# A change to a kernel

A Trainium2 kernel in raw Bass. Each change is traced through the code before it is run; then its result is given, and at the end why.

## The inputs

From the reference program:

~~~python
kernel_name = 'mk_cond_seq_d2_seqx_r8_4e81e3'
~~~

The reference program's inputs, by name, type and shape:

~~~text
x: float32 [2, 512, 144]
cond_1152: float32 [2, 144]
L0_cond_w_adaln: float32 [144, 864]
L0_cond_b_adaln: float32 [864]
L0_cond_w_qkv: float32 [144, 432]
L0_cond_b_qkv: float32 [432]
L0_cond_w_proj: float32 [144, 144]
L0_cond_b_proj: float32 [144]
L0_cond_w_gate: float32 [144, 4]
L0_cond_w1: float32 [4, 144, 576]
L0_cond_b1: float32 [4, 576]
L0_cond_w2: float32 [4, 576, 144]
L0_cond_b2: float32 [4, 144]
L1_cond_w_qkv: float32 [144, 432]
L1_cond_b_qkv: float32 [432]
L1_cond_w_proj: float32 [144, 144]
L1_cond_b_proj: float32 [144]
L1_cond_w_fc1: float32 [144, 576]
L1_cond_b_fc1: float32 [576]
L1_cond_w_fc2: float32 [576, 144]
L1_cond_b_fc2: float32 [144]
L1_cond_w_ada: float32 [144, 864]
L1_cond_b_ada: float32 [864]
~~~

## The kernel

This version passes the check below. Parts that the changes do not touch are left out, as marked.

~~~python
from contextlib import ExitStack
import concourse.bass as bass
from concourse import mybir
F32 = mybir.dt.float32
BF16 = mybir.dt.bfloat16
I32 = mybir.dt.int32
ALU = mybir.AluOpType
ACT = mybir.ActivationFunctionType
AX = mybir.AxisListType
P = 128
B, N, C = 2, 512, 144
NT = N // P
NH, HD = 16, 9
CR = C - P
E, HID = 4, 4 * C
CH = E * HID // P
E2 = E // 2
CHH = CH // 2
CH1 = -(-HID // P)
QKV = 3 + NT // 2
L = 2
EPS = 1e-6
SCALE = HD ** -0.5
PARTS = 3
PAIRS = PARTS * PARTS * HD
MROW = 96
MPARTS = 2
SROWS = MROW + MPARTS
G = 4
HG = NH // G
UNIT_LEAD = 6
OW = 32
STACK = {0: ((0, 2), (16, 1), (32, 0)), 1: ((49, 1), (65, 0)), 2: ((82, 0),)}
BIAS_ROWS = (48, 81, 98)
ROWS = 99
MASK1, MASK2 = 49, 82
WCOLS = {}
_at = 0
for _name, _n in (("qkv0", 3 * C), ("proj0", C), ("gate", E), ("w1", E * HID),
                  ("qkv1", 3 * C), ("proj1", C), ("fc1", HID)):
    WCOLS[_name] = (_at, _n)
    _at += _n
WN = _at
def schedule():
    s = [("ada", 0, 0), ("ln", 0, 0), ("ada", 0, 1), ("ada", 0, 2), ("turn", 0, 0, "a"), ("ln", 0, 1),
         ("qkv", 0, 0, 0, QKV), ("turn", 0, 1, "a"), ("ada", 1, 0), ("ada", 1, 1), ("qkv", 0, 1, 0, QKV), ("ada", 1, 2)]
    s += [("max", 0, u) for u in range(UNIT_LEAD)]
    for l in range(L):
        n0 = B * l
        after = {(4, 3): [("osplit", l, 0)], (5, 0): [("turn", l, 0, "a")], (5, 2): [("proj", l, 0), ("ln", l, 2)],
                 (7, 0): [("turn", l, 0, "b")]}
        if l == 0:
            after[7, 1] = [("gate", 0)]
        else:
            after[0, 3] = [("turn", l, 1, "a")]
            after[1, 0] = [("qkv", l, 1, 0, 1)]
            after[1, 1] = [("qkv", l, 1, 1, 2)]
            after[1, 2] = [("qkv", l, 1, 2, 3)]
            after[1, 3] = [("qkv", l, 1, 3, QKV)]
        for g in range(B * HG):
            for k in range(NT):
                s += [("slot", n0, g, k)] + after.get((g, k), [])
        s += [("tail", n0, 0)]
        if l == 0:
            s += [("tail", n0, 1), ("tail", n0, 2), ("osplit", l, 1), ("fc1", 0, 0, 0, CHH),
                  ("turn", l, 1, "a"), ("fc2", 0, 0, 0, 0, NT), ("proj", l, 1), ("ln", l, 3), ("fc2", 0, 0, 1, 0, NT),
                  ("fc1", 0, 1, 0, CHH), ("turn", l, 1, "b"), ("fc2", 0, 1, 0, 0, NT), ("gate", 1), ("fc2", 0, 1, 1, 0, NT),
                  ("ln", 1, 0), ("fc1", 1, 0, 0, CHH), ("turn", 1, 0, "a"), ("fc2", 1, 0, 0, 0, NT), ("qkv", 1, 0, 0, QKV),
                  ("fc2", 1, 0, 1, 0, NT)]
            s += [("fc1", 1, 1, 0, 5), ("max", B, 0), ("fc1", 1, 1, 5, 7), ("max", B, 1), ("fc1", 1, 1, 7, CHH)]
            for j in range(2 * NT):
                s += [("max", B, 2 + j // 2, j % 2 * NT // 2, (j % 2 + 1) * NT // 2),
                      ("fc2", 1, 1, j // NT, j % NT, j % NT + 1)]
            s += [("ln", 1, 1)]
            s += [("max", B, u) for u in range(6, UNIT_LEAD)]
        else:
            s += [("tail", n0, 1), ("tail", n0, 2), ("osplit", l, 1), ("mlp1", 0, 0, 0, 3), ("turn", l, 1, "a"),
                  ("proj", l, 1), ("ln", l, 3), ("mlp1", 0, 0, 3, CH1), ("mlp2", 0), ("turn", l, 1, "b"), ("mlp1", 1, 0, 0, CH1), ("mlp2", 1)]
    return s
SCHED = schedule()
LATE0, LATE1 = 10, 6
PIECES = (((0, G), (G, NH)), tuple((h, h + G) for h in range(0, NH, G)))
PIECES_AT = (((0, 1), (0, 3), (1, 1), (1, 3)), ((2, 0), (2, 1), (2, 3), (3, 1)))
def pieces_after(stage):
    if stage[0] == "qkv" and stage[2] == 0 and stage[4] == QKV:
        return [(B * stage[1], piece) for piece in range(len(PIECES[0]))]
    if stage[0] == "slot" and stage[2:] in PIECES_AT[stage[1] // B]:
        return [(stage[1] + 1, PIECES_AT[stage[1] // B].index(stage[2:]))]
    return []
def unit_of(stage):
    u = stage[2] if stage[0] == "max" else NT * stage[2] + stage[3] + UNIT_LEAD if stage[0] == "slot" else None
    return u if u is not None and u < B * NH else None
def tiles_of(stage):
    return stage[3:5] if stage[0] == "max" and len(stage) > 3 else (0, NT)
def turns_pair(stage):
    if stage[0] not in ("max", "slot") or tiles_of(stage)[1] < NT:
        return None
    u = stage[2] if stage[0] == "max" else NT * stage[2] + stage[3] + UNIT_LEAD
    return (NH * stage[1] + u) // 2 - 1 if u % 2 == 0 and 2 <= u <= B * NH else None
def finishes(stage):
    if stage[0] == "slot" and stage[2]:
        return stage[2] - 1, stage[3]
    if stage[0] == "tail":
        return B * HG - 1, stage[2]
    return None, None
def banks_used(stage):
    kind, s, t = stage[0], 0, 0
    if kind == "ada":
        t = B if stage[1:] == (0, 0) else 1
    elif kind == "turn":
        t = 2
    elif kind == "qkv":
        t = stage[4] - stage[3]
    elif kind == "proj":
        s = NT // 2
    elif kind == "gate":
        s = 1
    elif kind in ("fc1", "mlp1"):
        t = stage[4] - stage[3]
    elif kind == "fc2":
        s = stage[5] - stage[4]
    elif kind == "mlp2":
        s = NT
    if kind == "slot":
        t += G
    u = unit_of(stage)
    if u is not None:
        s += tiles_of(stage)[1] - tiles_of(stage)[0]
    if turns_pair(stage) is not None:
        t += 1
    if finishes(stage)[1] == 2:
        s += 1
    return s, t
S_AT, T_AT = [0], [0]
for _stage in SCHED:
    _s, _t = banks_used(_stage)
    S_AT.append(S_AT[-1] + _s)
    T_AT.append(T_AT[-1] + _t)
WHERE = {}
for _i, _stage in enumerate(SCHED):
    WHERE[_stage] = _i
PAIR_STAGE = [i for i, stage in enumerate(SCHED) if turns_pair(stage) is not None]
def pair_turned(pair):
    return T_AT[PAIR_STAGE[pair] + 1]
def tile_used(i):
    _, l, b, buf = SCHED[i]
    if buf == "b":
        return max(j for j, s in enumerate(SCHED)
                   if j > i and (s[:2] == ("fc1" if l == 0 else "mlp1", b)))
    first = min(j for j, s in enumerate(SCHED) if j > i and s[0] in ("qkv", "proj"))
    return max(j for j, s in enumerate(SCHED) if s[:3] == SCHED[first][:3])
BACK_STAGE = [i for i, stage in enumerate(SCHED) if finishes(stage)[1] == 2]
def turned_back(gn):
    return S_AT[BACK_STAGE[gn] + 1]
def scores_ended(n):
    n0, b = n - n % B, n % B
    return T_AT[WHERE[("slot", n0, HG * (b + 1) - 1, NT - 1)]] + G
def hidden_parts(e):
    lo, parts = (e % E2) * HID, []
    while lo < (e % E2 + 1) * HID:
        hi = min((lo // P + 1) * P, (e % E2 + 1) * HID)
        parts.append((lo // P, lo % P, lo % P + hi - lo))
        lo = hi
    return parts
def added_before(i):
    same = [j for j in range(i) if SCHED[j][0] == "fc2" and SCHED[j][1] == SCHED[i][1] and
            SCHED[j][4] < SCHED[i][5] and SCHED[i][4] < SCHED[j][5]]
    return same[-1] + 1 if same else i
def turned_at(i):
    kind, b = SCHED[i][0], SCHED[i][2 if SCHED[i][0] in ("qkv", "proj") else 1]
    buf = "a" if kind in ("qkv", "proj") else "b"
    return T_AT[max(j for j in range(i) if SCHED[j][0] == "turn" and SCHED[j][2:] == (b, buf)) + 1]
def hidden_made(i, c):
    for j in range(i - 1, -1, -1):
        if SCHED[j][0] in ("fc1", "mlp1") and SCHED[j][3] <= c < SCHED[j][4]:
            return T_AT[j] + c - SCHED[j][3] + 1
def build(nc, t, out):
    ctx = ExitStack()
    with ctx:
        def sb(name, shape, dt=F32):
            return ctx.enter_context(nc.sbuf_tensor(name, shape, dt))
        def sem(name):
            return ctx.enter_context(nc.semaphore(name))
        banks = [ctx.enter_context(nc.psum_tensor(f"bank{i}", [P, 512], F32)) for i in range(8)]
        S_BANKS, T_BANKS, O_BANKS = banks[0:3], banks[3:6], banks[6:8]
        NS, NTB = len(S_BANKS), len(T_BANKS)
        qk_dram = nc.dram_tensor("qk_parts", (B * L, 2, PARTS, HD * NH, N), BF16, kind="Internal").ap()
        mod_dram = nc.dram_tensor("modulation", (L, 3, B, 2, C), F32, kind="Internal").ap()
# ... lines 189 to 193 left out
        before = sb("before", [P, E, E])
# ... lines 195 to 201 left out
        wfc1 = sb("wfc1", [P, HID])
        wfc2 = sb("wfc2", [P, CH1, C])
        wstk = sb("wstk", [ROWS, WN], BF16)
        b2bc = sb("b2bc", [P, E, C])
# ... lines 206 to 231 left out
        rec = sb("rec", [P, NT, G])
        big = sb("big", [P, CHH * N])
        hmid = big[:, :].rearrange("p (c n) -> p c n", n=N)
        wraw = big[0:ROWS, 0:WN]
        qkf, qkp = [], []
        for place in (prob, prob, prob, big):
            qkf.append(place[:, 0:3 * N].rearrange("p (c n) -> p c n", c=3))
            qkp.append(place[:, 3 * N:3 * N + 9 * N // 2].bitcast(BF16)
                       .rearrange("p (c i n) -> p c i n", c=3, i=PARTS))
        stats = sb("stats", [P, B, NT, 6])
# ... lines 242 to 261 left out
        ld_raw = [sem("ld_raw0"), sem("ld_raw1")]
        ld_w = [sem(f"ld_w{l}") for l in range(L)]
        c_ready = sem("c_ready")
        buf_ready = sem("buf_ready")
        v_ready = [sem(f"v_ready{b}") for b in range(B)]
        s_full, s_free = sem("s_full"), sem("s_free")
        t_full, t_free = sem("t_full"), sem("t_free")
        silu_exp = sem("silu_exp")
        silu_done = sem("silu_done")
        mod_out = sem("mod_out")
        mod_in = [[sem(f"mod_in{l}{part}") for part in range(3)] for l in range(L)]
        w_split = sem("w_split")
        w_ready = sem("w_ready")
        pool_step = sem("pool_step")
# ... lines 276 to 289 left out
        dve_step = sem("dve_step")
# ... lines 291 to 293 left out
        def _(sp):
            def row(v):
                return v.rearrange("(a n) -> a n", a=1)
# ... lines 297 to 307 left out
            late = [(mod_in[l][part], mod[l][:, :, 2 * part:2 * part + 2, :], mod_dram[l, part].partition_broadcast(P))
                    for l, part in ((0, 1), (0, 2))]
            late += [(ld_w[0], wproj[0][:, :], t["L0_cond_w_proj"][0:P]), (ld_w[0], wgate[:, :], t["L0_cond_w_gate"][0:P])]
            late += [(ld_w[0], w1[:, e * HID:(e + 1) * HID], t["L0_cond_w1"][e, 0:P, :]) for e in range(E)]
            for k in range(0, CH, CH // 3):
                late.append((ld_w[0], w2[:, k * C:(k + CH // 3) * C].rearrange("p (k c) -> p k c", c=C),
                             w2f[:, k:k + CH // 3, :]))
            late += [(ld_w[0], b2bc[:, :, :], t["L0_cond_b2"].partition_broadcast(P)),
                     (ld_w[1], wqkv[1][:, :], t["L1_cond_w_qkv"][0:P]),
                     (ld_w[1], wproj[1][:, :], t["L1_cond_w_proj"][0:P]),
                     (ld_w[1], wfc1[:, :], t["L1_cond_w_fc1"][0:P]),
                     (ld_w[1], wfc2[:, 0:full, :], t["L1_cond_w_fc2"][0:full * P].rearrange("(k p) c -> p k c", p=P)),
                     (ld_w[1], wfc2[0:HID - full * P, full, :], t["L1_cond_w_fc2"][full * P:HID]),
                     (ld_w[1], bfc2[:, :], t["L1_cond_b_fc2"].partition_broadcast(P))]
            late += [(mod_in[1][part], mod[1][:, :, 2 * part:2 * part + 2, :], mod_dram[1, part].partition_broadcast(P))
                     for part in range(3)]
            assert len(late) == LATE0 + LATE1 + 3 * L - 1
            for i, stage in enumerate(SCHED):
                if stage[0] == "qkv":
# ... lines 327 to 373 left out
        def _(pool):
            G_ = nc.gpsimd
            sources = {"qkv0": ("L0_cond_w_qkv", "L0_cond_b_qkv"), "proj0": ("L0_cond_w_proj", "L0_cond_b_proj"),
                       "gate": ("L0_cond_w_gate", None), "w1": ("L0_cond_w1", "L0_cond_b1"),
                       "qkv1": ("L1_cond_w_qkv", "L1_cond_b_qkv"), "proj1": ("L1_cond_w_proj", "L1_cond_b_proj"),
                       "fc1": ("L1_cond_w_fc1", "L1_cond_b_fc1")}
            def load_raw(name):
                done = ld_raw[name != "qkv0"]
# ... lines 382 to 397 left out
            def link(ins):
                step[0] += 1
                ins.then_inc(pool_step, 1)
                pool.wait_ge(pool_step, step[0])
            def split_weights(a, n):
                raw, stk = wraw[:, a:a + n], wstk[:, a:a + n]
                link(G_.tensor_copy(stk, raw))
                link(G_.tensor_scalar(stk, stk, mask1[0:ROWS, 0:1], 0.0, ALU.mult, ALU.add))
                link(G_.tensor_tensor(raw, raw, stk, ALU.add))
                link(G_.tensor_copy(stk, raw))
                link(G_.tensor_scalar(stk, stk, mask2[0:ROWS, 0:1], 0.0, ALU.mult, ALU.add))
                return G_.tensor_tensor(stk, raw, stk, ALU.add)
# ... lines 410 to 425 left out
            pool.wait_ge(ld_raw[0], 16 * 6)
            split_weights(*WCOLS["qkv0"]).then_inc(w_split, 1)
            pool.wait_ge(w_split, 1)
            pair_of_ones = 0x3F803F80
            for b in range(B):
# ... lines 431 to 441 left out
            pool.wait_ge(ld_raw[1], 16 * (5 * 3 + 3 * E + 5 * 3))
            for k, (name, last) in enumerate((("proj0", "gate"), ("w1", "w1"), ("qkv1", "fc1"))):
                a = WCOLS[name][0]
                split_weights(a, sum(WCOLS[last]) - a).then_inc(w_split, 1)
        @block.vector
        def _(dve):
            V = nc.vector
            step = [0]
            def link(ins):
                step[0] += 1
                ins.then_inc(dve_step, 1)
                dve.wait_ge(dve_step, step[0])
            def take(at):
                dve.wait_ge(s_full, at + 1)
                return S_BANKS[at % NS]
            turn_stages = [i for i, stage in enumerate(SCHED) if stage[0] == "turn"]
            prepared = [0]
            def natural_free():
                if prepared[0]:
                    dve.wait_ge(t_full, T_AT[turn_stages[prepared[0] - 1] + 1])
                prepared[0] += 1
            def split_stack(src):
                col = {part: [r for rows in STACK.values() for r, q in rows if q == part] for part in range(PARTS)}
                at = {part: [stN[:, :, r:r + CR] for r in rows] for part, rows in col.items()}
                yield V.tensor_copy(at[0][0], src)
                V.tensor_copy(at[0][1], at[0][0]).then_inc(main_ready, 1)
                V.tensor_copy(at[0][2], at[0][0])
                yield V.tensor_tensor(rest[:, :, :], src, at[0][0], ALU.subtract)
                yield V.tensor_copy(at[1][0], rest[:, :, :])
                yield V.tensor_copy(at[1][1], at[1][0])
                V.tensor_tensor(at[2][0], rest[:, :, :], at[1][0], ALU.subtract).then_inc(nat_ready, 1)
            def heads_innermost(l):
                a = WCOLS[f"qkv{l}"][0]
                for src, dst in ((wqkv[l][:, :], wqk[l][:, :]), (wstk[:, a:a + 3 * C], wqk_stk[l][:, :])):
                    for w in range(2):
                        ins = V.tensor_copy(dst[:, w * P:(w + 1) * P].rearrange("p (d h) -> p d h", h=NH),
                                      src[:, w * C:(w + 1) * C].rearrange("p (h d) -> p d h", d=HD)[:, 0:HD - 1, :])
                    ins = V.tensor_copy(dst[:, 2 * P:2 * C], src[:, HD - 1:2 * C:HD])
                ins.then_inc(w_ready, 1)
# ... lines 481 to 490 left out
                def centre(tiles):
                    for k in tiles:
                        ins = V.scalar_tensor_tensor(hN[:, k, :], x[:, b, k, :], mv[:, b, k, 0:1],
                                                     mod[l][:, b, scale, :], ALU.subtract, ALU.mult)
                    return ins
# ... lines 496 to 501 left out
                        centre([newton])
                    yield V.tensor_tensor(nw[:, bs, 0, :], r, r, ALU.mult)
                    if amid and newton == 1:
                        centre([3])
                    yield V.scalar_tensor_tensor(nw[:, bs, 1, :], nw[:, bs, 0, :], -0.5, var[:, bs, :],
                                                 ALU.mult, ALU.mult)
                    yield V.scalar_tensor_tensor(r, nw[:, bs, 1, :], 1.5, r, ALU.add, ALU.mult)
                if not amid:
                    dve.wait_ge(t_free, T_AT[WHERE[("ada", 0, 0)] + 1])
                    yield centre(range(NT))
                yield from norm_end(l, b, shift)
            def norm_end(l, b, shift):
                for k in range(NT):
                    ins = V.scalar_tensor_tensor(hN[:, k, :], hN[:, k, :], rs[:, b, k:k + 1], mod[l][:, b, shift, :],
                                                 ALU.mult, ALU.add)
                yield ins
                yield from split_stack(hN[:, :, P:C])
            def norm_again(l, b, shift, scale):
                natural_free()
                for k in range(NT):
                    ins = V.scalar_tensor_tensor(hN[:, k, :], x[:, b, k, :], mv[:, b, k, 0:1], mod[l][:, b, scale, :],
                                                 ALU.subtract, ALU.mult)
                yield ins
                yield from norm_end(l, b, shift)
            waiting = []
            def advance():
                while waiting:
                    gen, last = waiting[0]
                    if last is not None:
                        dve.wait_ge(dve_step, last)
                    ins = next(gen, None)
                    if ins is not None:
                        step[0] += 1
                        ins.then_inc(dve_step, 1)
                        waiting[0] = (gen, step[0])
                        return
                    waiting.pop(0)
            def finish():
                while waiting:
                    advance()
            def run(gen):
                finish()
                waiting.append((gen, None))
                finish()
            def split_max_first(pair, s_at):
                if pair >= 2:
                    dve.wait_ge(t_full, pair_turned(pair - 2))
                dve.wait_ge(s_free, s_at)
                V.tensor_copy(mpart[:, pair % 2, 0, :], nmax[:, pair % 2, :]).then_inc(m_first, 1)
            def split_max_second(pair):
                dve.wait_ge(m_first, pair + 1)
                V.tensor_tensor(mpart[:, pair % 2, 1, :], nmax[:, pair % 2, :], mpart[:, pair % 2, 0, :],
                                ALU.subtract).then_inc(m_split, 1)
            def gate_rows(l, b, gate, tiles):
                return mod[l][:, b, gate, :].unsqueeze(1).to_broadcast([P, tiles, C])
            def split_chunk(n, c, copied):
                rows = (P, P, 2 * NH)[c]
                f, q = qkf[n][0:rows, c, :], qkp[n]
                dve.wait_ge(t_free, copied)
                yield V.tensor_tensor(f, f, q[0:rows, c, 0, :], ALU.subtract)
                yield V.tensor_copy(q[0:rows, c, 1, :], f)
                V.tensor_tensor(q[0:rows, c, 2, :], f, q[0:rows, c, 1, :], ALU.subtract).then_inc(qk_split, 1)
            def add_experts(b):
                yield V.tensor_tensor(y[:, :, :], y[:, :, :], gate_rows(0, b, 5, NT), ALU.mult)
                yield V.tensor_tensor(x[:, b], x[:, b], y[:, :, :], ALU.add)
            def add_mlp(b):
                yield V.tensor_tensor(y[:, :, :], y[:, :, :], gate_rows(1, b, 5, NT), ALU.mult)
                V.tensor_tensor(x[:, b], x[:, b], y[:, :, :], ALU.add).then_inc(x_ready, 1)
            for r in BIAS_ROWS:
                V.memset(stN[:, :, r:r + 1], 1.0)
            V.memset(ones[:, :], 1.0)
            V.memset(siluBr[:, :, :], 1.0)
            link(V.memset(Va[0][:, :, :, :], 0.0))
            V.memset(Va[0][:, :, :, HD:HD + 1], 1.0).then_inc(v_ready[0], 1)
            for i, stage in enumerate(SCHED):
                kind, s_at = stage[0], S_AT[i]
                if kind == "ada":
                    if stage[1:] == (0, 0):
                        dve.wait_ge(silu_exp, 2)
                        V.tensor_scalar(ex[:, :], ex[:, :], 1.0, None, ALU.add)
                        link(V.tensor_scalar(exr[:, :], exr[:, :], 1.0, None, ALU.add))
                        V.reciprocal(ex[:, :], ex[:, :])
                        link(V.reciprocal(exr[:, :], exr[:, :]))
                        V.tensor_tensor(cT[:, :], cT[:, :], ex[:, :], ALU.mult)
                        link(V.tensor_tensor(cTr[:, :], cTr[:, :], exr[:, :], ALU.mult))
                        for b in range(B):
                            V.tensor_scalar(siluB[:, b, :], ones[:, :], cT[:, b:b + 1], None, ALU.mult)
                            ins = V.tensor_scalar(siluBr[0:CR, b, :], ones[0:CR, :], cTr[:, b:b + 1], None, ALU.mult)
                        ins.then_inc(silu_done, 1)
                elif kind == "ln":
                    _, l, which = stage
                    b = which % B
                    for part in range(3):
                        if l or which >= B and part:
                            dve.wait_ge(mod_in[l][part], 16)
                    at = 3 * (which // B)
                    if stage == ("ln", 0, 0):
                        for c in range(B):
                            dve.wait_ge(ld_x[c], 16)
                        waiting.append((norm(slice(0, B), l, b, at, at + 1, amid=False), None))
                    elif stage == ("ln", 0, 1):
                        waiting.append((norm_again(l, b, at, at + 1), None))
                    else:
                        waiting.append((norm(slice(b, b + 1), l, b, at, at + 1), None))
                elif kind == "turn":
                    finish()
                    if prepared[0] == 1:
                        dve.wait_ge(ld_qkv, 16)
                        dve.wait_ge(w_split, 1)
                        heads_innermost(0)
                elif kind == "qkv":
                    _, l, b, first, last = stage
                    n = B * l + b
                    chunks = [c for c in range(3) if first <= c < last]
                    if n == B * L - 1:
                        for c in chunks:
                            waiting.append((split_chunk(n, c, T_AT[i] + c - first + 1), None))
                        continue
                    finish()
                    steps = [split_chunk(n, c, T_AT[i] + c + 1) for c in chunks]
                    made = [0] * 3
                    for part in range(PARTS):
                        for c in chunks:
                            if part:
                                dve.wait_ge(dve_step, made[c])
                            ins = next(steps[c], None)
                            if ins is not None:
                                step[0] += 1
                                ins.then_inc(dve_step, 1)
                                made[c] = step[0]
                elif kind == "osplit":
                    _, l, b = stage
                    finish()
                    natural_free()
                    run(split_stack(oN[b][:, :, P:C]))
                elif kind == "proj":
                    _, l, b = stage
                    dve.wait_ge(mod_in[l][1], 16)
                    for k in range(NT // 2):
                        bank = take(s_at + k)
                        V.tensor_tensor(attn[:, 2 * k:2 * k + 2, :], bank[:, 0:2 * C].rearrange("p (t c) -> p t c", t=2),
                                        gate_rows(l, b, 2, 2), ALU.mult).then_inc(s_free, 1)
                    dve.wait_ge(s_free, s_at + NT // 2)
                    link(V.tensor_tensor(x[:, b], x[:, b], attn[:, :, :], ALU.add))
                elif kind == "gate":
                    b = stage[1]
                    bank = take(s_at)
                    V.tensor_copy(lg[:, :, :], bank[:, 0:NT * E].rearrange("p (t e) -> p t e", e=E)).then_inc(s_free, 1)
                    dve.wait_ge(s_free, s_at + 1)
                    me = lg[:, :, :].unsqueeze(3).to_broadcast([P, NT, E, E])
                    other = lg[:, :, :].unsqueeze(2).to_broadcast([P, NT, E, E])
                    V.tensor_tensor(cmp[:, 0], other, me, ALU.is_gt)
                    V.tensor_tensor(cmp[:, 1], other, me, ALU.is_equal)
                    link(V.tensor_reduce(gmax[:, :], lg[:, :, :], AX.X, ALU.max))
                    V.tensor_tensor(lg[:, :, :], lg[:, :, :], gmax[:, :].unsqueeze(2).to_broadcast([P, NT, E]),
                                    ALU.subtract).then_inc(logit_ready, 1)
                    early = before[:, :, :].unsqueeze(1).to_broadcast([P, NT, E, E])
                    link(V.tensor_tensor(cmp[:, 1], cmp[:, 1], early, ALU.mult))
                    link(V.tensor_tensor(cmp[:, 0], cmp[:, 0], cmp[:, 1], ALU.add))
                    link(V.tensor_reduce(rank[:, :, :], cmp[:, 0], AX.X, ALU.add))
                    dve.wait_ge(gate_exp, b + 1)
                    link(V.scalar_tensor_tensor(gex[:, :, :], rank[:, :, :], 2.0, gex[:, :, :], ALU.is_lt, ALU.mult))
                    link(V.tensor_reduce(gsum[:, :], gex[:, :, :], AX.X, ALU.add))
                    link(V.reciprocal(gsum[:, :], gsum[:, :]))
                    V.tensor_tensor(cw[b][:, :, :], gex[:, :, :], gsum[:, :].unsqueeze(2).to_broadcast([P, NT, E]),
                                    ALU.mult).then_inc(cw_ready, 1)
                elif stage == ("fc1", 0, 1, 0, CHH):
                    dve.wait_ge(ld_w[1], 16 * LATE1)
                    dve.wait_ge(w_split, 4)
                    heads_innermost(1)
                elif kind == "fc2":
                    _, b, half, e2, lo, hi = stage
                    if half == 0 and e2 == 0 and lo == 0:
                        dve.wait_ge(cw_ready, b + 1)
                        dve.wait_ge(ld_w[0], 16 * LATE0)
                        finish()
                        for e in range(E):
                            for k in range(NT):
                                if e == 0:
                                    ins = V.tensor_scalar(y[:, k, :], b2bc[:, 0, :], cw[b][:, k, 0:1], None, ALU.mult)
                                else:
                                    ins = V.scalar_tensor_tensor(y[:, k, :], b2bc[:, e, :], cw[b][:, k, e:e + 1],
                                                                 y[:, k, :], ALU.mult, ALU.add)
                            link(ins)
                    e = E2 * half + e2
                    dve.wait_ge(s_free, S_AT[added_before(i)])
                    for k in range(lo, hi):
                        bank = take(s_at + k - lo)
                        V.scalar_tensor_tensor(y[:, k, :], bank[:, 0:C], cw[b][:, k, e:e + 1], y[:, k, :],
                                               ALU.mult, ALU.add).then_inc(s_free, 1)
                        for _ in range(3):
                            advance()
                    dve.wait_ge(s_free, S_AT[i + 1])
                    if half and e2 and hi == NT:
                        waiting.append((add_experts(b), None))
                elif kind == "mlp2":
                    b = stage[1]
                    if b:
                        finish()
                        dve.wait_ge(x_ready, b)
                    for k in range(NT):
                        bank = take(s_at + k)
                        V.tensor_tensor(y[:, k, :], bank[:, 0:C], bfc2[:, :], ALU.add).then_inc(s_free, 1)
                        if b < B - 1:
                            for _ in range(4):
                                advance()
                        elif k % 2:
                            pair = slice(k - 1, k + 1)
                            dve.wait_ge(s_free, s_at + k + 1)
                            link(V.tensor_tensor(y[:, pair, :], y[:, pair, :], gate_rows(1, b, 5, 2), ALU.mult))
                            V.tensor_tensor(x[:, b, pair, :], x[:, b, pair, :], y[:, pair, :],
                                            ALU.add).then_inc(x_ready, 1)
                    if b < B - 1:
                        waiting.append((add_mlp(b), None))
                u = unit_of(stage)
                if u is not None:
                    pair, odd = (NH * stage[1] + u) // 2, u % 2
                    half = pair % 2
                    for k in range(*tiles_of(stage)):
                        bank = take(s_at + k - tiles_of(stage)[0])
                        V.tensor_reduce(nmax[:, half, odd * NT + k:odd * NT + k + 1], bank[:, :], AX.X, ALU.max,
                                        negate=True).then_inc(s_free, 1)
                        if k == 0 and not odd and u:
                            split_max_first(pair - 1, s_at)
                        elif k == 1 and not odd and u:
                            split_max_second(pair - 1)
                        else:
                            advance()
                            if stage[1] and u < B * NH // 2:
                                advance()
                if turns_pair(stage) is not None and u is None:
                    split_max_first(turns_pair(stage), s_at)
                    split_max_second(turns_pair(stage))
                g, k = finishes(stage)
                if k == 1 and kind == "tail":
                    gn = HG * stage[1] + g
                    dve.wait_ge(p_used, NT * (gn + 1))
                    dve.wait_ge(s_full, turned_back(gn - 2))
                    V.tensor_copy(oT[:, gn % 2, :], O_BANKS[gn % 2][:, :]).then_inc(o_copied, 1)
                if k == 2:
                    b, hg = g // HG, g % HG
                    at = S_AT[i + 1] - 1
                    o = take(at)[:, :].rearrange("p (t g w) -> p t g w", t=NT, g=G)
                    link(V.reciprocal(rec[:, :, :], o[:, :, :, HD]))
                    dst = oN[b][:, :, hg * G * HD:(hg + 1) * G * HD].rearrange("p t (g d) -> p t g d", d=HD)
                    V.tensor_tensor(dst, o[:, :, :, 0:HD], rec[:, :, :].unsqueeze(3).to_broadcast([P, NT, G, HD]),
                                    ALU.mult).then_inc(s_free, 1)
                    dve.wait_ge(s_free, at + 1)
        @block.scalar
        def _(act):
            A = nc.scalar
            last_use = {}
            def take(at):
                act.wait_ge(t_full, at + 1)
                return T_BANKS[at % NTB]
            act.dma_start(cT[:, :], t["cond_1152"][:, 0:P].rearrange("b c -> c b"),
                          allow_slow_non_contiguous=True).then_inc(ld_c, 16)
            act.dma_start(cTr[:, :], t["cond_1152"][:, P:C].rearrange("b c -> c b"),
                          allow_slow_non_contiguous=True).then_inc(ld_c, 16)
            for i, stage in enumerate(SCHED):
                kind, t_at = stage[0], T_AT[i]
                if kind == "ada":
                    _, l, part = stage
                    if stage[1:] == (0, 0):
                        act.wait_ge(ld_c, 32)
                        A.activation(ex[:, :], cT[:, :], ACT.Exp, scale=-1.0).then_inc(silu_exp, 1)
                        A.activation(exr[:, :], cTr[:, :], ACT.Exp, scale=-1.0).then_inc(silu_exp, 1)
                    for j in range(B if stage[1:] == (0, 0) else 1):
                        bank = take(t_at + j)
                        for r in range(2):
                            bias = 1.0 if 2 * part + r in (1, 4) else 0.0
                            cols = slice(r * C, (r + 1) * C)
                            if stage[1:] == (0, 0):
                                ins = A.activation(mod[0][:, j, r, :], bank[:, cols], ACT.Copy, bias=bias)
                            else:
                                ins = A.activation(mod_row[l, part][:, r, :], bank[0:B, cols], ACT.Copy, bias=bias)
                        ins.then_inc(t_free, 1)
                elif kind == "turn":
                    _, l, b, buf = stage
                    key = buf if buf == "a" else (buf, b)
                    if key in last_use:
                        j = last_use[key]
                        if SCHED[j][0] == "proj":
                            act.wait_ge(s_full, S_AT[j + 1])
                        else:
                            act.wait_ge(t_full, T_AT[j + 1])
# ... lines 788 to 791 left out
                    A.activation(hS[buf][b][:, :], bank[0:ROWS, 0:N // 2].bitcast(BF16), ACT.Copy).then_inc(t_free, 1)
                elif kind == "qkv":
                    _, l, b, first, last = stage
                    n = B * l + b
# ... lines 796 to 799 left out
                    if n == B + 1 and first == 0:
                        act.wait_ge(s_full, S_AT[WHERE[("fc2", 1, 1, 1, NT - 1, NT)] + 1])
                    for c in range(first, last):
                        bank = take(t_at + c - first)
# ... lines 804 to 808 left out
                        if c == 3 and n < B:
                            act.wait_ge(v_ready[n], 1)
                        elif c == 3:
                            act.wait_ge(p_used, NT * HG * (n - 1))
                        k = c - 3
                        A.activation(Va[b][:, 2 * k:2 * k + 2, :, 0:HD],
                                     bank[:, 0:2 * C].rearrange("p (t h d) -> p t h d", t=2, d=HD),
                                     ACT.Copy).then_inc(t_free, 1)
                elif kind == "gate":
                    b = stage[1]
                    act.wait_ge(logit_ready, b + 1)
                    if b:
                        act.wait_ge(cw_ready, b)
                    A.activation(gex[:, :, :], lg[:, :, :], ACT.Exp).then_inc(gate_exp, 1)
                elif kind in ("fc1", "mlp1"):
                    lo, hi = stage[3:5]
                    prev = [j for j in range(i) if SCHED[j][0] in ("fc2", "mlp2")]
                    if prev and lo == 0:
                        act.wait_ge(s_full, S_AT[prev[-1] + 1])
                    if stage[:2] == ("mlp1", 0) and lo == 0:
                        act.wait_ge(qk_out[B * L - 1], 4 * 16)
                    if kind == "fc1" and stage[1:] == (0, 0, 0, CHH):
                        act.wait_ge(w_split, 4)
                    for c in range(lo, hi):
                        rows = P if kind == "fc1" else min(P, HID - c * P)
                        bank = take(t_at + c - lo)
                        A.activation(hmid[0:rows, c, :], bank[0:rows, :], ACT.Gelu_apprx_tanh).then_inc(t_free, 1)
                if kind == "slot":
                    _, n0, g, k = stage
                    done = NT * (HG * n0 + g) + k
                    if g == 0 and k == 0:
                        act.wait_ge(qk_out[1 if n0 == 0 else B], 4 * 16)
                    for j in range(G):
                        bank = take(t_at + j)
# ... lines 843 to 865 left out
        def _(pe):
            M = nc.tensor
            turns = [0]
            from_attention = set()
            def fill_s(at):
                if at >= NS:
                    pe.wait_ge(s_free, at - NS + 1)
                return S_BANKS[at % NS]
            def fill_t(at):
                if at >= NTB:
                    pe.wait_ge(t_free, at - NTB + 1)
                return T_BANKS[at % NTB]
            def stacked(name, lo, hi):
                a, _ = WCOLS[name]
                return wstk[:, a + lo:a + hi]
            def second(n0, g, k):
                gn = HG * n0 + g
                b, h0 = g // HG, G * (g % HG)
                if k == 0 and gn >= 2:
                    pe.wait_ge(o_copied, gn - 1)
                pe.wait_ge(t_free, T_AT[WHERE[("slot", n0, g, k)]] + G)
                for j in range(G):
                    ins = M.matmul(O_BANKS[gn % 2][OW * j:OW * (j + 1), :], Va[b][:, k, h0 + j, :],
                                   probs[:, k % 2, j, :], start=(k == 0), stop=(k == NT - 1), skip_group_check=True)
                ins.then_inc(p_used, 1)
            for i, stage in enumerate(SCHED):
                kind, s_at, t_at = stage[0], S_AT[i], T_AT[i]
                if kind == "ada":
                    _, l, part = stage
# ... lines 895 to 900 left out
                    for j, (rows, main, others) in enumerate(outs):
                        bank = fill_t(t_at + j)
                        M.matmul(bank[0:rows, 0:2 * C], main, wada[l][:, cols], start=True, stop=False)
                        M.matmul(bank[0:rows, 0:2 * C], others, wadar[l][:, cols], start=False, stop=True)\
                            .then_inc(t_full, 1)
                elif kind == "turn":
                    _, l, b, buf = stage
                    turns[0] += 1
# ... lines 909 to 921 left out
                    ins.then_inc(t_full, 1)
                elif kind == "qkv":
                    _, l, b, first, last = stage
                    h, s = hT["a"][b], hS["a"][b]
                    turned = turned_at(i)
                    pe.wait_ge(t_free, turned - 1)
                    pe.wait_ge(w_ready, 1 + l)
                    pe.wait_ge(*((ld_qkv, 16) if l == 0 else (ld_w[1], 16 * LATE1)))
                    for c, lo, cols in ((0, 0, P), (1, P, P), (2, 2 * P, 2 * NH)):
                        if first <= c < last:
# ... lines 932 to 936 left out
                    for k2 in range(max(first - 3, 0), last - 3):
# ... lines 938 to 944 left out
                        ins.then_inc(t_full, 1)
                elif kind == "proj":
                    _, l, b = stage
                    h, s = hT["a"][b], hS["a"][b]
                    turned = turned_at(i)
                    pe.wait_ge(t_free, turned - 1)
                    pe.wait_ge(w_split, 2 if l == 0 else 4)
                    pe.wait_ge(ld_w[l], 16 * (LATE1 if l else LATE0))
                    for k2 in range(NT // 2):
                        bank = fill_s(s_at + k2)
                        for k in range(2):
                            at = slice((2 * k2 + k) * P, (2 * k2 + k + 1) * P)
                            M.matmul(bank[:, k * C:(k + 1) * C], h[:, at], wproj[l][:, :], start=True, stop=False)
                            if k2 == 0 and k == 0:
                                pe.wait_ge(t_free, turned)
                            ins = M.matmul(bank[:, k * C:(k + 1) * C], s[:, at], stacked(f"proj{l}", 0, C),
                                           start=False, stop=True)
                        ins.then_inc(s_full, 1)
                elif kind == "gate":
                    b = stage[1]
                    h, s = hT["b"][b], hS["b"][b]
# ... lines 966 to 972 left out
                    ins.then_inc(s_full, 1)
                elif kind in ("fc1", "mlp1"):
                    b = stage[1]
                    h, s = hT["b"][b], hS["b"][b]
                    name, w, base = ("w1", w1, CHH * stage[2]) if kind == "fc1" else ("fc1", wfc1, 0)
                    first, last = stage[3:5]
                    pe.wait_ge(w_split, 3 if kind == "fc1" else 4)
                    turned = turned_at(i)
                    pe.wait_ge(t_free, turned - 1)
                    for c in range(first, last):
                        rows = P if kind == "fc1" else min(P, HID - c * P)
                        lo = (base + c) * P
                        bank = fill_t(t_at + c - first)
# ... lines 986 to 988 left out
                        M.matmul(bank[0:rows, :], stacked(name, lo, lo + rows), s[:, :], start=False, stop=True)\
                            .then_inc(t_full, 1)
                elif kind in ("fc2", "mlp2"):
                    b = stage[1]
                    first, last = stage[4:6] if kind == "fc2" else (0, NT)
                    for k in range(first, last):
# ... lines 995 to 997 left out
                            else:
                                parts = [(c, 0, min(P, HID - c * P)) for c in range(CH1)]
                            for c, lo, hi in parts:
                                if k == first:
                                    pe.wait_ge(t_free, hidden_made(i, c))
                                if kind == "fc2":
                                    chunk = CHH * stage[2] + c
                                    w = w2[lo:hi, chunk * C:(chunk + 1) * C]
                                else:
# ... lines 1007 to 1012 left out
                for k4 in range(NT):
# ... lines 1014 to 1022 left out
                    if kind == "slot":
                        _, n0, g, k = stage
                        b, h0 = g // HG, G * (g % HG)
                        if k == 0 and k4 % 2 == 0:
                            pair = (NH * n0 + G * g + k4) // 2
                            pe.wait_ge(m_in[pair % 4], 16 * (pair // 4 + 1))
                        bank = fill_t(t_at + k4)
                        M.matmul(bank[:, :], Ks[b][0:SROWS, h0 + k4, k * P:(k + 1) * P], Qs[b][0:SROWS, h0 + k4, :],
                                 start=True, stop=True).then_inc(t_full, 1)
                if kind == "slot" and (g or k):
                    second(n0, *((g, k - 1) if k else (g - 1, NT - 1)))
                if kind == "tail" and stage[2] == 0:
                    second(stage[1], B * HG - 1, NT - 1)
                pair = turns_pair(stage)
# ... lines 1037 to 1042 left out
                if k == 2:
                    gn = HG * stage[1] + g
                    pe.wait_ge(o_copied, gn + 1)
                    bank = fill_s(S_AT[i + 1] - 1)
                    for q in range(NT):
                        ins = M.transpose(bank[:, q * P:(q + 1) * P], oT[:, gn % 2, q * P:(q + 1) * P], ident[:, :])
                    ins.then_inc(s_full, 1)
def kernel(**inputs):
# ... lines 1051 to 1056 left out
    for name, value in inputs.items():
        a = _np.ascontiguousarray(value)
        arrays[f"in_{name}_dram"] = a
        args[name] = nc.dram_tensor(f"in_{name}_dram", a.shape, _mybir.dt.from_np(a.dtype),
                                    kind="ExternalInput").ap()
    out = nc.dram_tensor("out_0_dram", (B, N, C), F32, kind="ExternalOutput").ap()
# ... lines 1063 to 1066 left out
~~~

## The check

Each version is built for the chip and then run in the instruction-level simulator with its race detector on. The run must end, and the outputs must be finite and agree with the reference within bounds. A version can fail by a data race, a semaphore race, a deadlock, NaN or inf, wrong values, a read of memory that it has not written, or a refusal by the build. The simulator fills memory that was never written with NaN and refuses most reads of bytes that still belong to an earlier tile.

## Change 1, to the kernel above

~~~diff
--- before.py
+++ after.py
@@ -665,10 +665,12 @@
                     link(V.reciprocal(gsum[:, :], gsum[:, :]))
                     V.tensor_tensor(cw[b][:, :, :], gex[:, :, :], gsum[:, :].unsqueeze(2).to_broadcast([P, NT, E]),
                                     ALU.mult).then_inc(cw_ready, 1)
-                elif stage == ("fc1", 0, 1, 0, CHH):
-                    dve.wait_ge(ld_w[1], 16 * LATE1)
-                    dve.wait_ge(w_split, 4)
-                    heads_innermost(1)
+                elif kind in ("fc1", "mlp1"):
+                    finish()
+                    if stage == ("fc1", 0, 1, 0, CHH):
+                        dve.wait_ge(ld_w[1], 16 * LATE1)
+                        dve.wait_ge(w_split, 4)
+                        heads_innermost(1)
                 elif kind == "fc2":
                     _, b, half, e2, lo, hi = stage
                     if half == 0 and e2 == 0 and lo == 0:
~~~

### Trace

1. The diff has one hunk, in the vector stream. The branch for `("fc1", 0, 1, 0, CHH)` becomes a branch for every `fc1` and `mlp1` stage and calls `finish()` first. The `ld_w[1]` and `w_split` waits with `heads_innermost(1)` stay under the old stage test. No buffer, bank or semaphore is new. What moves is when queued generators (such as `norm`) issue on VectorE, including their `dve_step` waits.

2. Does an earlier `finish()` block on something later? At `fc1 (0,0,0,CHH)` the queue is empty, because `osplit` just ran `finish()` and `run(...)`. At `fc1 (0,1,0,CHH)` the queue holds the rest of `ln (0,3)`, whose buffer wait `natural_free()` names a turn that PE has issued already. The next stage, `turn`, drained it anyway. At `fc1 (1,0,0,CHH)` the queue holds `add_experts(0)` and `ln (1,0)`; VectorE issues nothing else there, and `turn (1,0,"a")` follows at once. No cycle shows.

3. The three pieces `fc1 (1,1,0,5)`, `(1,1,5,7)`, `(1,1,7,CHH)`: `qkv (1,0)` has n = 2, not 3, so it drained the queue and completed its chunks in place. The `fc2` with half = 0 queues nothing. All three calls are empty.

4. Layer 1, end: `mlp1 (0,0,0,3)` comes after `osplit`, so its queue is empty. Then come `turn (1,1,"a")`, `proj`, `ln (1,3)` (which queues a `norm`), and `mlp1 (0,0,3,CH1)`. Here the new `finish()` runs all of that `norm` before `mlp2 (0)`. `natural_free()` needs only `turn (1,1,"a")`, earlier on PE, so it does not hang. Part of `norm` is left out.

5. What did that `norm` do inside `mlp2 (0)`? The loop is `V.tensor_tensor(y[:, k, :], bank[:, 0:C], bfc2[:, :], ALU.add).then_inc(s_free, 1)` followed, for b = 0, by `for _ in range(4): advance()`. With the norm queued, `advance()` puts `dve.wait_ge(dve_step, last)` and further steps between the y writes and whatever reads y later. After the change `waiting` is empty, so all 16 calls return without issuing a thing.

6. After the loop: `waiting.append((add_mlp(b), None))`. The next stage is `turn (1,1,"b")`, whose first act is `finish()`. `advance()` sees `last` = None, so no wait, and issues `V.tensor_tensor(y[:, :, :], y[:, :, :], gate_rows(1, b, 5, NT), ALU.mult)`. It reads all of y right after the k = 3 write.

7. Is there another wait that closes it? The `fc2` branch ends with `dve.wait_ge(s_free, S_AT[i + 1])`; the `mlp2` branch has no such line for b = 0. The b = 1 path has `dve.wait_ge(s_free, s_at + k + 1)`, but only there. `take(s_at + 3)` waits on `s_full`. With NS = 3, PE fills that bank after `s_free` reached s_at + 1, so this proves only that the k = 0 write completed. Writes k = 1, 2, 3 stay unproved; k = 3 is issued after every wait in the stage.

8. Does VectorE's queue order suffice? The Trainium skill's VectorE page says that the pipeline drain does not make a same-engine read after write safe: the tail of a tile just written was read stale without a semaphore. So y[:, 3, :] is written and then read with nothing ordering the two.

9. Was it ordered before? The norm of one batch has statistics steps (left out), Newton triples, one `norm_end` yield and four `split_stack` yields. Only if it spanned the twelve calls after k = 0 to 2 would a wait fall after the k = 3 write; the unseen count cannot be summed exactly, but the passing version implies it. The changed version does not depend on that count, since the queue is fully drained.

10. Remaining place: `mlp1 (1,0,0,CH1)` follows `turn`, which finished `add_mlp(0)`; `mlp2 (1)` then waits `x_ready` and its own `s_free`. That one closes.

11. Forecast: builds and does not hang, but `add_mlp(0)` reads y while the last `mlp2 (0)` writes are unordered with it, on every schedule. The race detector should report a data race on y.

Verdict before the run: it fails with a data race (chance of passing: 5 in 100).

### Result

The version failed with a data race.

~~~text
RaceCondition: Single-core race (core 0)
READ(y) without proper synchronization with prior op WRITE(y) which is DVE instruction #821, but this READ is only synchronized with DVE instructions through #820.
Prior Instruction I-1994 : DVE TensorTensor wait:S[s_full]>=316 out=[dt.float32@y_set+144:[[576, 128], [1, 144]]] in=[dt.float32@bank0_set:[[512, 128], [1, 144]], dt.float32@bfc2_set:[[144, 128], [1, 144]]] op=AluOpType.add  update:S[s_free]++1
Current Instruction I-1999 : DVE TensorTensor out=[dt.float32@y_set:[[576, 128], [1, 576]]] in=[dt.float32@y_set:[[576, 128], [1, 576]], dt.float32@mod1_set+720:[[1728, 128], [0, 4], [1, 144]]] op=AluOpType.mult  update:S[dve_step]++1
~~~

## Trying a fix

Steps 6 and 7 found this fault. The WRITE at `y_set+144` is k = 1 (314 = `s_at`, `s_full` >= 316), DVE #821; the `add_mlp(0)` READ is ordered only through #820. A full `s_free` count must stand between them.

~~~diff
--- before.py
+++ after.py
@@ -715,4 +715,5 @@
                                             ALU.add).then_inc(x_ready, 1)
                     if b < B - 1:
+                        dve.wait_ge(s_free, S_AT[i + 1])
                         waiting.append((add_mlp(b), None))
                 u = unit_of(stage)
~~~

`S_AT[i + 1]` counts all four `mlp2 (0)` releases, each made by VectorE before the wait, so every y write has completed before `add_mlp(0)` reads y. The wait depends on nothing later and cannot deadlock; later increments are ordered after it. The `fc2` branch already has the same line. The remaining risk is a second ordering that the queued `norm` used to supply, in lines left out; the printed queue users show none. Chance of passing: 94 in 100.

The patched version passed the check.

The run confirms that `dve.wait_ge(s_free, S_AT[i + 1])` orders all four `mlp2 (0)` writes before `add_mlp(0)` reads y; the patched version was not run on a chip. It cures the fault. Nothing is given up: the next VectorE instruction is that read, from `turn (1,1,"b")`, and the added `finish()` calls stay. The printed code shows no other place to mend.

## Why change 1 failed

The rule is that a VectorE instruction which reads what an earlier one wrote needs, between the two, an explicit drain or a wait that proves the write complete, by counting it or something that comes after it; queue order and the automatic pipeline drain do not supply it, as the VectorE page states. In the first kernel the `norm` of `ln (1,3)` was still queued when `mlp2 (0)` began, since no printed stage between them drains the queue. That its `dve_step` waits covered all four y writes is inferred, because `norm` is partly left out.

On a chip it is unclear. The VectorE page says that the drain does not make a same-engine read after write safe, but one intervening op removed the staleness measured there. The k = 1 pair has two between, and the adjacent k = 3 columns are read last. Not run.

The trace in hindsight. The forecast was right, and steps 5 to 7 decided it. The message names k = 1 where step 8 stressed "y[:, 3, :]"; step 7 had listed both. Step 9 rested on left-out `norm` lines and inferred the earlier protection from the passing result; no run settles that count. The patched version ran to its end with every `finish()` of the change in place, which bears out step 2's finding of no cycle.

To carry over. When queued work is drained earlier, list the waits it used to place among later instructions of the same engine, and check that each following read after write on VectorE still has, between the two, a wait that covers the write or an explicit drain.
